# Pacing and hand-over of landed row blocks in the Pool engine's edge-gather loop

A Trainium2 kernel in raw Bass, reviewed for correctness before it was run.

## The reference

~~~python
import numpy as np
import jax
import jax.numpy as jnp
def _softmax(x, axis=-1):
    return jax.nn.softmax(x, axis=axis)
def _gelu(x):
    return jax.nn.gelu(x, approximate=True)
def _silu(x):
    return jax.nn.silu(x)
def _sigmoid(x):
    return jax.nn.sigmoid(x)
def _layernorm(x, axis=-1, eps=1e-05):
    m = jnp.mean(x, axis=axis, keepdims=True)
    v = jnp.var(x, axis=axis, keepdims=True)
    return (x - m) / jnp.sqrt(v + eps)
def _scatter_add(tgt, idx, src, axis=0):
    return tgt.at[idx].add(src)
def _segment_sum(src, seg, n):
    return jax.ops.segment_sum(src, seg, n)
kernel_name = 'mk_gnn_ffn_d2_gnn_r8_eeffc4'
def setup_inputs(seed: int=0):
    np.random.seed(seed)
    _w = jnp.asarray
    def _rec_inputs():
        import jax
        import jax.numpy as jnp
        _gk = jax.random.key(seed)
        x = -0.0003713 + 1 * jax.random.normal(jax.random.fold_in(_gk, 1), (6250, 256), jnp.float32)
        src = jax.random.randint(jax.random.fold_in(_gk, 2), (100000,), 0, 6250, jnp.int32)
        dst = jnp.minimum((6250 * jax.random.uniform(jax.random.fold_in(_gk, 3), (100000,)) ** 2.0).astype(jnp.int32), 49999)
        _o = jnp.argsort(dst, stable=True)
        src = src[_o]
        dst = dst[_o]
        edge_type_16 = jax.random.randint(jax.random.fold_in(_gk, 13), (100000,), 0, 16, jnp.int32)
        return (x, src, dst, edge_type_16)
    x, src, dst, edge_type_16 = _rec_inputs()
    def _L0_gnn_setup():
        import jax, jax.numpy as jnp
        import numpy as np
        N_NODES = 6250
        N_EDGES = 100000
        HDIM = 256
        NUMRELS = 16
        def _gru_cell(x, h, w_ih, w_hh, b_ih, b_hh):
            gi = x @ w_ih.T + b_ih
            gh = h @ w_hh.T + b_hh
            i_r, i_z, i_n = jnp.split(gi, 3, axis=-1)
            h_r, h_z, h_n = jnp.split(gh, 3, axis=-1)
            r = jax.nn.sigmoid(i_r + h_r)
            z = jax.nn.sigmoid(i_z + h_z)
            n = jnp.tanh(i_n + r * h_n)
            return (1.0 - z) * n + z * h
        key = jax.random.key(seed)
        ks = jax.random.split(key, 9)
        h = jax.random.normal(ks[0], (N_NODES, HDIM), dtype=jnp.float32)
        relvectors = jax.random.normal(ks[1], (NUMRELS, HDIM), dtype=jnp.float32)
        s = 1.0 / np.sqrt(HDIM)
        w_ih = jax.random.uniform(ks[2], (3 * HDIM, HDIM), minval=-s, maxval=s, dtype=jnp.float32)
        w_hh = jax.random.uniform(ks[3], (3 * HDIM, HDIM), minval=-s, maxval=s, dtype=jnp.float32)
        b_ih = jax.random.uniform(ks[4], (3 * HDIM,), minval=-s, maxval=s, dtype=jnp.float32)
        b_hh = jax.random.uniform(ks[5], (3 * HDIM,), minval=-s, maxval=s, dtype=jnp.float32)
        edge_src = jax.random.randint(ks[6], (N_EDGES,), 0, N_NODES, dtype=jnp.int32)
        edge_dst = jax.random.randint(ks[7], (N_EDGES,), 0, N_NODES, dtype=jnp.int32)
        edge_rel = jax.random.randint(ks[8], (N_EDGES,), 0, NUMRELS, dtype=jnp.int32)
        return {'h': h, 'relvectors': relvectors, 'w_ih': w_ih, 'w_hh': w_hh, 'b_ih': b_ih, 'b_hh': b_hh, 'edge_src': edge_src, 'edge_dst': edge_dst, 'edge_rel': edge_rel}
    _L0_gnn_all = _L0_gnn_setup()
    _L0_gnn_in = {k: v for k, v in _L0_gnn_all.items() if k in ('relvectors', 'w_ih', 'w_hh', 'b_ih', 'b_hh')}
    del _L0_gnn_all
    def _L0_ffn_setup():
        import jax, jax.numpy as jnp
        import numpy as np
        B, A = (512, 8)
        IN, OUT = (256, 256)
        SH1, SH2 = (256, 128)
        EH1, EH2 = (128, 64)
        E, TOPK = (4, 2)
        def _shared_mlp(x, W1, b1, W2, b2, W3, b3):
            h = jax.nn.relu(x @ W1 + b1)
            h = jax.nn.relu(h @ W2 + b2)
            return h @ W3 + b3
        def _experts_mlp(x, eW1, eb1, eW2, eb2, eW3, eb3):
            h = jax.nn.relu(jnp.einsum('baf,efh->ebah', x, eW1) + eb1[:, None, None, :])
            h = jax.nn.relu(jnp.einsum('ebah,ehg->ebag', h, eW2) + eb2[:, None, None, :])
            o = jnp.einsum('ebag,ego->ebao', h, eW3) + eb3[:, None, None, :]
            return jnp.moveaxis(o, 0, -1)
        key = jax.random.key(seed)
        ks = jax.random.split(key, 16)
        s = 0.05
        return {'x': jax.random.normal(ks[0], (B, A, IN), jnp.float32), 'sW1': jax.random.normal(ks[1], (IN, SH1), jnp.float32) * s, 'sb1': jnp.zeros((SH1,), jnp.float32), 'sW2': jax.random.normal(ks[2], (SH1, SH2), jnp.float32) * s, 'sb2': jnp.zeros((SH2,), jnp.float32), 'sW3': jax.random.normal(ks[3], (SH2, OUT), jnp.float32) * s, 'sb3': jnp.zeros((OUT,), jnp.float32), 'eW1': jax.random.normal(ks[4], (E, IN, EH1), jnp.float32) * s, 'eb1': jnp.zeros((E, EH1), jnp.float32), 'eW2': jax.random.normal(ks[5], (E, EH1, EH2), jnp.float32) * s, 'eb2': jnp.zeros((E, EH2), jnp.float32), 'eW3': jax.random.normal(ks[6], (E, EH2, OUT), jnp.float32) * s, 'eb3': jnp.zeros((E, OUT), jnp.float32), 'gW': jax.random.normal(ks[7], (IN, E), jnp.float32) * s, 'gb': jnp.zeros((E,), jnp.float32)}
    _L0_ffn_all = _L0_ffn_setup()
    _L0_ffn_in = {k: v for k, v in _L0_ffn_all.items() if k in ('sW1', 'sb1', 'sW2', 'sb2', 'sW3', 'sb3', 'eW1', 'eb1', 'eW2', 'eb2', 'eW3', 'eb3', 'gW', 'gb')}
    del _L0_ffn_all
    def _L1_gnn_setup():
        import jax, jax.numpy as jnp
        import numpy as np
        N_NODES = 12500
        N_EDGES = 200000
        IN_DIM = 256
        OUT_DIM = 256
        key = jax.random.key(seed)
        k1, k2, k3 = jax.random.split(key, 3)
        x = jax.random.normal(k1, (N_NODES, IN_DIM), dtype=jnp.float32)
        limit = 0.1 * np.sqrt(6.0 / (IN_DIM + OUT_DIM))
        W = jax.random.uniform(k2, (OUT_DIM, IN_DIM), dtype=jnp.float32, minval=-limit, maxval=limit)
        b = jnp.zeros((OUT_DIM,), dtype=jnp.float32)
        edge_index = jax.random.randint(k3, (2, N_EDGES), 0, N_NODES, dtype=jnp.int64)
        return {'x': x, 'W': W, 'b': b, 'edge_index': edge_index}
    _L1_gnn_all = _L1_gnn_setup()
    _L1_gnn_in = {k: v for k, v in _L1_gnn_all.items() if k in ('W', 'b')}
    del _L1_gnn_all
    def _L1_ffn_setup():
        import jax, jax.numpy as jnp
        import numpy as np
        TOP_K = 2
        LN_EPS = 1e-05
        key = jax.random.key(seed)
        ks = jax.random.split(key, 8)
        B, S, D, E, H = (16, 1024, 256, 8, 1024)
        x = jax.random.normal(ks[0], (B, S, D), dtype=jnp.float32)
        Wr = jax.random.normal(ks[1], (D, E), dtype=jnp.float32) * 0.1
        br = jnp.zeros((E,), dtype=jnp.float32)
        ln_g = jnp.ones((E, D), dtype=jnp.float32)
        ln_b = jnp.zeros((E, D), dtype=jnp.float32)
        W1 = jax.random.normal(ks[2], (E, D, H), dtype=jnp.float32) * (1.0 / np.sqrt(D))
        b1 = jnp.zeros((E, H), dtype=jnp.float32)
        W2 = jax.random.normal(ks[3], (E, H, D), dtype=jnp.float32) * (1.0 / np.sqrt(H))
        b2 = jnp.zeros((E, D), dtype=jnp.float32)
        return {'x': x, 'Wr': Wr, 'br': br, 'ln_g': ln_g, 'ln_b': ln_b, 'W1': W1, 'b1': b1, 'W2': W2, 'b2': b2}
    _L1_ffn_all = _L1_ffn_setup()
    _L1_ffn_in = {k: v for k, v in _L1_ffn_all.items() if k in ('Wr', 'br', 'ln_g', 'ln_b', 'W1', 'b1', 'W2', 'b2')}
    del _L1_ffn_all
    return {'x': x, 'src': src, 'dst': dst, 'edge_type_16': edge_type_16, 'L0_gnn_relvectors': _L0_gnn_in['relvectors'], 'L0_gnn_w_ih': _L0_gnn_in['w_ih'], 'L0_gnn_w_hh': _L0_gnn_in['w_hh'], 'L0_gnn_b_ih': _L0_gnn_in['b_ih'], 'L0_gnn_b_hh': _L0_gnn_in['b_hh'], 'L0_ffn_sW1': _L0_ffn_in['sW1'], 'L0_ffn_sb1': _L0_ffn_in['sb1'], 'L0_ffn_sW2': _L0_ffn_in['sW2'], 'L0_ffn_sb2': _L0_ffn_in['sb2'], 'L0_ffn_sW3': _L0_ffn_in['sW3'], 'L0_ffn_sb3': _L0_ffn_in['sb3'], 'L0_ffn_eW1': _L0_ffn_in['eW1'], 'L0_ffn_eb1': _L0_ffn_in['eb1'], 'L0_ffn_eW2': _L0_ffn_in['eW2'], 'L0_ffn_eb2': _L0_ffn_in['eb2'], 'L0_ffn_eW3': _L0_ffn_in['eW3'], 'L0_ffn_eb3': _L0_ffn_in['eb3'], 'L0_ffn_gW': _L0_ffn_in['gW'], 'L0_ffn_gb': _L0_ffn_in['gb'], 'L1_gnn_W': _L1_gnn_in['W'], 'L1_gnn_b': _L1_gnn_in['b'], 'L1_ffn_Wr': _L1_ffn_in['Wr'], 'L1_ffn_br': _L1_ffn_in['br'], 'L1_ffn_ln_g': _L1_ffn_in['ln_g'], 'L1_ffn_ln_b': _L1_ffn_in['ln_b'], 'L1_ffn_W1': _L1_ffn_in['W1'], 'L1_ffn_b1': _L1_ffn_in['b1'], 'L1_ffn_W2': _L1_ffn_in['W2'], 'L1_ffn_b2': _L1_ffn_in['b2']}
def reference(x, src, dst, edge_type_16, L0_gnn_relvectors, L0_gnn_w_ih, L0_gnn_w_hh, L0_gnn_b_ih, L0_gnn_b_hh, L0_ffn_sW1, L0_ffn_sb1, L0_ffn_sW2, L0_ffn_sb2, L0_ffn_sW3, L0_ffn_sb3, L0_ffn_eW1, L0_ffn_eb1, L0_ffn_eW2, L0_ffn_eb2, L0_ffn_eW3, L0_ffn_eb3, L0_ffn_gW, L0_ffn_gb, L1_gnn_W, L1_gnn_b, L1_ffn_Wr, L1_ffn_br, L1_ffn_ln_g, L1_ffn_ln_b, L1_ffn_W1, L1_ffn_b1, L1_ffn_W2, L1_ffn_b2):
    import jax
    import jax.numpy as jnp
    def _L0_gnn_ref(h, relvectors, w_ih, w_hh, b_ih, b_hh, edge_src, edge_dst, edge_rel):
        import jax, jax.numpy as jnp
        import numpy as np
        N_NODES = 6250
        N_EDGES = 100000
        HDIM = 256
        NUMRELS = 16
        def _gru_cell(x, h, w_ih, w_hh, b_ih, b_hh):
            gi = x @ w_ih.T + b_ih
            gh = h @ w_hh.T + b_hh
            i_r, i_z, i_n = jnp.split(gi, 3, axis=-1)
            h_r, h_z, h_n = jnp.split(gh, 3, axis=-1)
            r = jax.nn.sigmoid(i_r + h_r)
            z = jax.nn.sigmoid(i_z + h_z)
            n = jnp.tanh(i_n + r * h_n)
            return (1.0 - z) * n + z * h
        msg = h[edge_src] + relvectors[edge_rel]
        red = jax.ops.segment_sum(msg, edge_dst, num_segments=h.shape[0])
        return _gru_cell(red, h, w_ih, w_hh, b_ih, b_hh)
    def _L0_ffn_ref(x, sW1, sb1, sW2, sb2, sW3, sb3, eW1, eb1, eW2, eb2, eW3, eb3, gW, gb):
        import jax, jax.numpy as jnp
        import numpy as np
        B, A = (512, 8)
        IN, OUT = (256, 256)
        SH1, SH2 = (256, 128)
        EH1, EH2 = (128, 64)
        E, TOPK = (4, 2)
        def _shared_mlp(x, W1, b1, W2, b2, W3, b3):
            h = jax.nn.relu(x @ W1 + b1)
            h = jax.nn.relu(h @ W2 + b2)
            return h @ W3 + b3
        def _experts_mlp(x, eW1, eb1, eW2, eb2, eW3, eb3):
            h = jax.nn.relu(jnp.einsum('baf,efh->ebah', x, eW1) + eb1[:, None, None, :])
            h = jax.nn.relu(jnp.einsum('ebah,ehg->ebag', h, eW2) + eb2[:, None, None, :])
            o = jnp.einsum('ebag,ego->ebao', h, eW3) + eb3[:, None, None, :]
            return jnp.moveaxis(o, 0, -1)
        all_out = _experts_mlp(x, eW1, eb1, eW2, eb2, eW3, eb3)
        shared = _shared_mlp(x, sW1, sb1, sW2, sb2, sW3, sb3)
        gates = jax.nn.softmax(x @ gW + gb, axis=-1)
        topv, topi = jax.lax.top_k(gates, TOPK)
        topw = jax.nn.softmax(topv, axis=-1)
        sel = jnp.take_along_axis(all_out, topi[:, :, None, :], axis=-1)
        gated = jnp.sum(sel * topw[:, :, None, :], axis=-1)
        return shared + gated
    def _L1_gnn_ref(x, W, b, edge_index):
        import jax, jax.numpy as jnp
        import numpy as np
        N_NODES = 12500
        N_EDGES = 200000
        IN_DIM = 256
        OUT_DIM = 256
        num_nodes = x.shape[0]
        src, tgt = (edge_index[0], edge_index[1])
        xt = jnp.einsum('ni,oi->no', x, W) + b
        out = jax.ops.segment_sum(xt[src], tgt, num_segments=num_nodes)
        deg = jax.ops.segment_sum(jnp.ones_like(tgt, dtype=x.dtype), tgt, num_segments=num_nodes)
        out = out / (deg + 1.0)[:, None]
        return out
    def _L1_ffn_ref(x, Wr, br, ln_g, ln_b, W1, b1, W2, b2):
        import jax, jax.numpy as jnp
        import numpy as np
        TOP_K = 2
        LN_EPS = 1e-05
        B, S, D = x.shape
        N = B * S
        xt = x.reshape(N, D)
        logits = xt @ Wr + br
        probs = jax.nn.softmax(logits, axis=-1)
        top_p, top_idx = jax.lax.top_k(probs, TOP_K)
        weights = top_p / top_p.sum(axis=-1, keepdims=True)
        mu = xt.mean(axis=-1, keepdims=True)
        var = ((xt - mu) ** 2).mean(axis=-1, keepdims=True)
        xn = (xt - mu) * jax.lax.rsqrt(var + LN_EPS)
        xe = xn[None, :, :] * ln_g[:, None, :] + ln_b[:, None, :]
        h = jax.nn.gelu(jnp.einsum('end,edh->enh', xe, W1) + b1[:, None, :], approximate=False)
        y = jnp.einsum('enh,ehd->end', h, W2) + b2[:, None, :]
        y_tok = jnp.transpose(y, (1, 0, 2))
        sel = jnp.take_along_axis(y_tok, top_idx[:, :, None], axis=1)
        out = (weights[:, :, None] * sel).sum(axis=1)
        return out.reshape(B, S, D)
    edge_index = jnp.stack([src, dst])
    x = x + _L0_gnn_ref(_layernorm(x, axis=-1), L0_gnn_relvectors, L0_gnn_w_ih, L0_gnn_w_hh, L0_gnn_b_ih, L0_gnn_b_hh, src, dst, edge_type_16)
    x = x + _L0_ffn_ref(_layernorm(x, axis=-1)[None], L0_ffn_sW1, L0_ffn_sb1, L0_ffn_sW2, L0_ffn_sb2, L0_ffn_sW3, L0_ffn_sb3, L0_ffn_eW1, L0_ffn_eb1, L0_ffn_eW2, L0_ffn_eb2, L0_ffn_eW3, L0_ffn_eb3, L0_ffn_gW, L0_ffn_gb)[0]
    x = x + _L1_gnn_ref(_layernorm(x, axis=-1), L1_gnn_W, L1_gnn_b, edge_index)
    x = x + _L1_ffn_ref(_layernorm(x, axis=-1)[None], L1_ffn_Wr, L1_ffn_br, L1_ffn_ln_g, L1_ffn_ln_b, L1_ffn_W1, L1_ffn_b1, L1_ffn_W2, L1_ffn_b2)[0]
    return x
_drawn_inputs = setup_inputs
def setup_inputs(seed=0):
    import zlib
    import numpy as np
    out = dict(_drawn_inputs(seed))
    spreads = {'L0_ffn_sb1': (0.0, 0.312),
     'L0_ffn_sb2': (0.0, 0.1),
     'L0_ffn_sb3': (0.0, 0.1),
     'L0_ffn_eb1': (0.0, 0.597),
     'L0_ffn_eb2': (0.0, 0.383),
     'L0_ffn_eb3': (0.0, 0.1),
     'L0_ffn_gb': (0.0, 0.415),
     'L1_gnn_b': (0.0, 0.1),
     'L1_ffn_br': (0.0, 0.1),
     'L1_ffn_ln_g': (1.0, 0.2),
     'L1_ffn_ln_b': (0.0, 0.1),
     'L1_ffn_b1': (0.0, 0.1),
     'L1_ffn_b2': (0.0, 0.1)}
    factors = {'L0_gnn_b_ih': 3.516, 'L0_gnn_b_hh': 4.639}
    for name, (base, spread) in spreads.items():
        noise = np.random.default_rng([zlib.crc32(name.encode()), seed]).standard_normal(out[name].shape)
        drawn = base * np.exp(spread * noise) if base else spread * noise
        out[name] = jnp.asarray(drawn.astype(out[name].dtype))
    for name, factor in factors.items():
        out[name] = (out[name] * factor).astype(out[name].dtype)
    return out
~~~

## The kernel before

This version passed the check below.

Parts that the change does not touch are left out, as marked.

~~~python
from contextlib import ExitStack
import concourse.bass as bass
from concourse import mybir
F32 = mybir.dt.float32
F16 = mybir.dt.float16
FR = mybir.dt.float32r
I32 = mybir.dt.int32
ALU = mybir.AluOpType
ACT = mybir.ActivationFunctionType
AX = mybir.AxisListType.X
ds = bass.ds
P = 128
N = 6250
D = 256
C = D // P
NE = 100000
RELS = 16
NT = (N + P - 1) // P
NPAD = NT * P
GW = 4
GROUPS = NT // GW
SIZES = [1] + [GW] * (GROUPS - 1) + [GW // 2] * 2
LAST = len(SIZES) - 1
W = GW * P
EP, EJ = 112, 7
CHUNKS = EP * EJ
U = 4
M = 8
MH = 8
LANDED = 4
BLOCKS = CHUNKS // U
PASS = -(-(BLOCKS + M) // M) * M
SPAN = 1024
KCOLS = (1 + PASS) * U
PARTS = 2
ROW = PARTS * D
PITCH = ROW + 2 * RELS
SCALE = 2048.0
BIG = float(1 << 20)
EPS = 1e-5
H = 1024
HC = H // P
E0 = 4
G_HIGH, G_ONE, G_LOW, G_AGAIN, G_ROWS = 0, 4, 5, 9, 14
E1 = 8
TT = 256
SUB = TT // P
CAP = NPAD + TT
YB = 4
ECOLS = CAP // P
LCOLS = E1 * ECOLS + SUB
TURN_CREDIT = 3
CREDIT = 1
LOOP = "the loop's bounds and the edge windows keep it inside"
def program(nc, a, out):
    assert NT == GROUPS * GW + 1 and EP * EJ * P >= NE and BLOCKS % LANDED == 0 and BLOCKS % 2 == 0 and M == MH and PASS % M == 0
    def narrow(value, low, high):
        return nc.s_assert_within(value, low, high, skip_runtime_bounds_check_because=LOOP)
    with ExitStack() as ctx:
        def sem(name):
            return ctx.enter_context(nc.semaphore(name))
        def sb(name, shape, dt, where=None):
            return (where or ctx).enter_context(nc.sbuf_tensor(name, shape, dt))
        bank = [ctx.enter_context(nc.psum_tensor(f"bank{i}", [P, 512], F32)) for i in range(8)]
        free_after = nc.dram_tensor("free_after", (NT, PASS), I32).ap()
        table1 = nc.dram_tensor("table1", (NPAD, PARTS * D), F16).ap()
        table2 = nc.dram_tensor("table2", (NPAD, PARTS * D), F16).ap()
        normal = nc.dram_tensor("normal", (NPAD, D), F32).ap()
        results = nc.dram_tensor("results", (2 * NPAD + TT, D), F32).ap()
# ... lines 70 to 91 left out
        passes = sb("passes", [1, 1], I32, graph)
        frees = sb("frees", [1, PASS], I32, graph)
        early = sb("early", [1, NT], I32, graph)
        tbase = sb("tbase", [P, NT], F32, graph)
# ... lines 96 to 109 left out
        class Chain:
            def __init__(self, eng, name, per):
                self.eng, self.sem, self.per = eng, sem(name), per
            def begin(self, round_):
                base = round_ * self.per
                self.base, self.n = base if isinstance(base, int) else self.eng.snap(base), 0
            def link(self, instruction):
                self.n += 1
# ... lines 118 to 123 left out
        def size(g):
            return SIZES[g] if isinstance(g, int) else GW
        def first_tile(g):
            return NT - first_window(g) - size(g) if isinstance(g, int) else g * -GW + (NT - 1)
        def slot_of(g, i):
            return size(g) - 1 - i
        def first_window(g):
            return sum(SIZES[:g]) if isinstance(g, int) else g * GW - (GW - 1)
        def ln_stats(dve, chain, var_ready, std_ready, g, w, w0):
            ln_variance(dve, chain, var_ready, w, w0, stats, mean_var)
# ... lines 134 to 152 left out
        def ln_sqrt(act, var_ready, std_ready, g, w, mean_var_=None, stdev_=None, scaled=False):
            mean_var_, stdev_ = mean_var_ or mean_var, stdev_ or stdev
            act.wait_ge(var_ready, g + 1)
            nc.scalar.activation(stdev_[:, 0:w], mean_var_[:, 0:w, 1], ACT.Sqrt, bias=(eps_scaled if scaled else eps)[:, 0:1],
                                 scale=1.0 / SCALE ** 2 if scaled else 1.0).then_inc(std_ready, 1)
        setup = ctx.enter_context(ExitStack())
        weights = {}
# ... lines 160 to 211 left out
        hot_words = onehot[:, :, :].rearrange("p s d -> p (s d)").bitcast(F32)
        upto, upto_i, base_i, free_i = (hot_words[:, k * PASS:(k + 1) * PASS] for k in range(4))
        upto_i, base_i, free_i = (v.bitcast(I32) for v in (upto_i, base_i, free_i))
        at_block = hot_words[:, 4 * PASS:6 * PASS].rearrange("p (k d) -> p k d", d=PASS)
        ring_words = rows[:, :, :].rearrange("p s d -> p (s d)").bitcast(F32)
        wraw = [ring_words[:, j0 * D:j1 * D].rearrange("p (j i) -> p j i", i=D) for j0, j1 in ((0, 6), (6, 12), (12, 14))]
# ... lines 218 to 255 left out
        WEIGHT_LOADS = 30
        with nc.Block() as block:
            @block.sync
            def _(sp):
# ... lines 260 to 275 left out
                def store(g, w, buffers):
                    part_ = buffers[5]
                    sp.wait_ge(s_lo, TURN_CREDIT + 2 * g + (2 if w > 1 else 1))
                    sp.dma_start(table1[ds(g * W, w * P), :].rearrange("(t p) d -> p t d", p=P),
                                 part_[:, 0:w, :]).then_inc(s_out, 16)
# ... lines 281 to 285 left out
            def _(pool):
# ... lines 287 to 290 left out
                nc.gpsimd.iota(iw[4][:, :], pattern=[[0, GW], [1, E1]], base=0, channel_multiplier=0).then_inc(iotas, 1)
                nc.gpsimd.iota(upto_i[:, :], pattern=[[1, PASS]], base=0, channel_multiplier=0).then_inc(iotas, 1)
                nc.gpsimd.iota(base_i[:, :], pattern=[[1, PASS]], base=MH - M + 1, channel_multiplier=PASS).then_inc(iotas, 1)
                nc.gpsimd.iota(place[:, :], pattern=[[2 * P, NT], [1, 2]], base=1, channel_multiplier=2)
                nc.gpsimd.memset(ident[:, :], 0.0).then_inc(consts_ready, 1)
# ... lines 296 to 373 left out
            def _(dve):
# ... lines 375 to 411 left out
                for n in range(3):
                    dst = (dstT, srcT, typeT)[n]
                    c0 = 0 if n == 1 else U
                    view = dst[:, c0:c0 + CHUNKS].rearrange("p (k j) -> p j k", j=EJ)
                    for half in range(2):
                        dve.wait_ge(edges_turned, 2 * n + half + 1)
                        j0, k = (0, 4) if half == 0 else (4, 3)
                        nc.vector.tensor_copy(
                            view[:, j0:j0 + k, :],
# ... lines 421 to 453 left out
                nth = scan(nth, spare_b, ALU.add)
                chain.link(nc.vector.scalar_tensor_tensor(top, nth, float(PASS), last, ALU.mult, ALU.add))
                chain.link(nc.vector.tensor_scalar(top[:, 0:1], top[:, 0:1], 0.0, None, ALU.max))
                top = scan(top, first, ALU.max)
                chain.link(nc.vector.tensor_scalar(last, nth, float(PASS), 1.0, ALU.mult, ALU.subtract))
                chain.link(nc.vector.tensor_tensor(last, last, bump, ALU.mult))
                chain.link(nc.vector.tensor_tensor(top[:, 0:NT - 1], top[:, 0:NT - 1], last[:, 1:NT], ALU.max))
                chain.link(nc.vector.tensor_scalar(top[:, NT - 1:NT], nth[:, NT - 1:NT], float(PASS), float(BLOCKS - 1),
                                                   ALU.mult, ALU.add))
                nc.vector.memset(windows[:, 0:1], 0)
# ... lines 464 to 468 left out
                nc.vector.tensor_scalar(passes[:, :], nth[:, NT - 1:NT], 1.0, None, ALU.add)
                chain.link(nc.vector.tensor_scalar(last, nth, -float(PASS), 1.0, ALU.mult, ALU.add))
                nc.vector.tensor_tensor(windows[:, 2 * NT + 1:3 * NT], last[:, 1:NT], top[:, 0:NT - 1], ALU.add)
                chain.link(nc.vector.tensor_scalar(early[:, :], windows[:, NT:2 * NT], float(MH), None, ALU.min))
                nc.vector.memset(at_block[0:NT, 1, :], 1.0)
                chain.link(nc.vector.tensor_tensor(nth, nth, bump, ALU.subtract))
                chain.link(nc.vector.scalar_tensor_tensor(bump[:, 1:NT], nth[:, 1:NT], -float(PASS), top[:, 0:NT - 1],
                                                          ALU.mult, ALU.add))
                nc.vector.memset(nth[:, 0:1], BIG)
                nc.vector.memset(bump[:, 0:1], BIG).then_inc(col_ready, 1)
                dve.wait_ge(row_ready, 2)
                chain.link(nc.vector.tensor_copy(col[0:NT, 0:2], bank[7][0:NT, 2 * NT:2 * NT + 2]))
                nc.vector.tensor_scalar(on_pass[0:NT, 0, :], upto[0:NT, 0:NT], col[0:NT, 1:2], None, ALU.is_equal)
                nc.vector.tensor_scalar(on_pass[0:NT, 1, :], upto[0:NT, 0:NT], col[0:NT, 1:2], None, ALU.is_gt)
                nc.vector.tensor_scalar(at_block[0:NT, 0, :], upto[0:NT, :], float(M), col[0:NT, 0:1],
                                        ALU.subtract, ALU.is_ge).then_inc(col_ready, 1)
                dve.wait_ge(row_ready, 3)
                nc.vector.tensor_tensor(free_i[0:NT, :], bank[7][0:NT, 2 * P:2 * P + PASS], base_i[0:NT, :],
                                        ALU.add).then_inc(lohi_ready, 1)
                dve.wait_ge(consts_ready, 7)
                def columns(first):
                    return ident[0:G_ROWS, first:first + E0].unsqueeze(2).to_broadcast([G_ROWS, E0, 64])
                nc.vector.tensor_tensor(sel[:, :].rearrange("p (e k) -> p e k", k=64), columns(G_HIGH), columns(G_LOW),
                                        ALU.add)
                nc.vector.tensor_reduce(is_high[:, :], ident[0:G_ROWS, 0:G_AGAIN], AX, ALU.add)
                chain.link(nc.vector.tensor_reduce(is_low[:, :], ident[0:G_ROWS, G_AGAIN:G_ROWS], AX, ALU.add))
                dve.wait_ge(loads_done, 16 * weights["loads"])
                dve.wait_ge(raw_high, 3)
                nc.vector.tensor_tensor(sW3[1][:, :, :], sW3_raw, sW3[0][:, :, :].bitcast(F32), ALU.subtract)
                nc.vector.tensor_tensor(eW3[1][:, :, :], eW3_raw, eW3[0][:, :, :].bitcast(F32), ALU.subtract)
                chain.link(nc.vector.tensor_tensor(b_l3_low, b_l3_raw, b_l3[:, :].bitcast(F32), ALU.subtract))
                chain.link(nc.vector.tensor_scalar(b_l3_low, b_l3_low, is_low[:, 0:1], None, ALU.mult))
                chain.link(nc.vector.scalar_tensor_tensor(b_l3[:, :], b_l3[:, :].bitcast(F32), is_high[:, 0:1], b_l3_low,
                                                          ALU.mult, ALU.add))
                turned = 0
                for dst, blocks in ((wihT, 6), (whhT, 6)):
                    for c in range(C):
                        for j0 in range(0, blocks, 4):
                            k = min(4, blocks - j0)
                            turned += 1
                            dve.wait_ge(raw_high, 3 + turned)
                            o = slice(j0 * P, (j0 + k) * P)
                            nc.vector.tensor_tensor(dst[1][:, c, o], bank[(turned - 1) % 6][:, 0:k * P],
                                                    dst[0][:, c, o].bitcast(F32), ALU.subtract).then_inc(raw_copied, 1)
                for c in range(C):
                    turned += 1
                    dve.wait_ge(raw_turned, turned)
                    nc.vector.tensor_scalar(gcnT[:, c, :], bank[(turned - 1) % 6][:, 0:D], 1.0 / SCALE, None,
                                            ALU.mult).then_inc(raw_copied, 1)
                chain.link(nc.vector.tensor_tensor(brz[:, :], bih[:, 0:4], bhh[:, 0:4], ALU.add))
                chain.end()
                variance_chain, rstd_chain = Chain(dve, "variance_chain", 1), Chain(dve, "rstd_chain", 1)
                dve.wait_ge(x_loaded, 16)
                dve.wait_ge(x_tail_loaded, 16)
                def stages(g, w, buffers):
                    stats_, mean_var_, stdev_, rstd_, h4_, part_ = buffers
                    def variance():
                        variance_chain.begin(g)
                        ln_variance(dve, variance_chain, s_var, w, g * GW, stats_, mean_var_)
                    def normalise():
                        rstd_chain.begin(g)
                        ln_rstd_(dve, rstd_chain, s_std, g, w, stdev_, rstd_)
                        nc.vector.tensor_copy(ln_mean[:, ds(g * GW, w)], mean_var_[:, 0:w, 0])
                        nc.vector.tensor_scalar(ln_rstd[:, ds(g * GW, w)], rstd_[:, 0:w], 1.0 / SCALE, None, ALU.mult)
                        dve.wait_ge(s_hi, TURN_CREDIT + 2 * g - 2)
                        ln_apply(g * GW, w, h4_, mean_var_, rstd_).then_inc(s_h, 1)
                    def first_rest():
                        dve.wait_ge(s_h, g + 1)
                        for half, lo, k in halves(w):
                            dve.wait_ge(s_hi, TURN_CREDIT + 2 * g + half + 1)
                            nc.vector.tensor_tensor(part_[:, lo:lo + k, D:2 * D], h4_[:, lo:lo + k, :],
                                                    part_[:, lo:lo + k, 0:D], ALU.subtract).then_inc(s_lo, 1)
                    return [variance, normalise, first_rest]
                table1_groups(dve, stages)
            @block.tensor
            def _(pe):
                pe.wait_ge(consts_ready, 7)
                for n in range(3):
                    pe.wait_ge(edges_float, n + 1)
                    for half in range(2):
                        j0, k = (0, 4) if half == 0 else (4, 3)
                        for j in range(k):
                            j_ = EJ - 1 - (j0 + j)
                            last = nc.tensor.matmul(bank[2 * n + half][:, j * EP:(j + 1) * EP],
                                                    edge_f[n][0:EP, j_ * P:(j_ + 1) * P], mirror[0:EP, :],
                                                    start=True, stop=True, skip_group_check=True)
                        last.then_inc(edges_turned, 1)
                pe.wait_ge(lohi_ready, 1)
                for n in range(2):
                    last = nc.tensor.transpose(bank[6][0:NT, n * EP:(n + 1) * EP], lohi[0:EP, n, :],
                                               ident[0:EP, 0:EP])
                last.then_inc(lohi_turned, 1)
                pe.wait_ge(col_ready, 1)
                for n in range(2):
                    last = nc.tensor.matmul(bank[7][0:1, n * NT:(n + 1) * NT], col[0:NT, 5 + n:6 + n], ident[0:NT, 0:NT],
                                            start=True, stop=True)
                last.then_inc(row_ready, 1)
                pe.wait_ge(col_ready, 2)
                for n, row in enumerate((3, 4)):
                    last = nc.tensor.matmul(bank[7][0:NT, 2 * NT + n:2 * NT + n + 1], tables[0:1, row, :], ones[0:1, 0:1],
                                            start=True, stop=True)
                last.then_inc(row_ready, 1)
                pe.wait_ge(col_ready, 3)
                for n in range(2):
                    last = nc.tensor.matmul(bank[7][0:NT, 2 * P:2 * P + PASS], on_pass[0:NT, n, :], at_block[0:NT, n, :],
                                            start=n == 0, stop=n == 1)
                last.then_inc(row_ready, 1)
                pe.wait_ge(loads_done, 16 * weights["loads"])
                pe.wait_ge(edges_copied, 6)
                turned = 0
                for n, blocks in enumerate((6, 6, 2)):
                    for c in range(C):
                        for j0 in range(0, blocks, 4):
                            k = min(4, blocks - j0)
                            if turned >= 6:
                                pe.wait_ge(raw_copied, turned - 5)
                            for j in range(k):
                                last = nc.tensor.transpose(bank[turned % 6][:, j * P:(j + 1) * P],
                                                           wraw[n][:, j0 + j, c * P:(c + 1) * P], ident[:, :])
                            last.then_inc(raw_turned, 1)
                            turned += 1
        setup.close()
        class Gather:
            def __init__(self, name, table, with_types):
                self.table, self.with_types = table, with_types
                self.pitch = PITCH if with_types else ROW
                self.landed = [sem(f"{name}_rows_landed{m}") for m in range(LANDED)]
                self.rows_ready = sem(name + "_rows_ready")
                self.frees = sem(name + "_frees")
                self.used = sem(name + "_used")
                self.hot = sem(name + "_onehot_ready")
                self.done = sem(name + "_window_done")
                self.evacuated = sem(name + "_window_evacuated")
        def window_first(eng, t):
            return eng.value_load(windows[0:1, ds(t, 1)], min_val=0, max_val=NT * PASS)
        def ring(eng, n, blocks):
            return narrow(eng.snap((n % blocks) * U), 0, (blocks - 1) * U)
        def pool_chunks(pool, q):
            count = pool.value_load(passes[0:1, 0:1], min_val=1, max_val=NT)
            with pool.Fori(0, count) as p:
                pool.dma_start(frees[:, :], free_after[ds(p, 1), :]).then_inc(q.frees, 16)
                pool.wait_ge(q.frees, p * 16 + 16)
                settled(pool)
                def ready(i, blocks):
                    pool.wait_ge(q.landed[i % LANDED],
                                 p * (BLOCKS // LANDED * 16 * U) + (i // LANDED + 1) * (16 * U))
                    pool.sem_inc(q.rows_ready, blocks)
                def free(i):
                    pool.wait_ge(q.used, pool.value_load(frees[0:1, i:i + 1], min_val=1, max_val=NT * (PASS + 1) + MH))
                    settled(pool)
                free(0)
                for i in range(BLOCKS):
                    for s in range(U):
                        if i % 2 == 1 and s == U // 2:
                            ready(i - 1, 1)
                        k = i * U + s
                        nc.gpsimd.indirect_dma_start(
                            out=rows[:, k % (M * U), 0:ROW], out_offset=None, in_=q.table,
                            in_offset=bass.IndirectOffsetOnAxis(srcT[:, k:k + 1], axis=0)).then_inc(q.landed[i % LANDED], 16)
                    if i + 1 < BLOCKS:
                        free(i + 1)
                    if i % 2 == 1:
                        ready(i, 1 if i < BLOCKS - 1 else 1 + PASS - BLOCKS)
        def dve_onehots(dve, q, t, late):
            if late:
                blocks = dve.value_load(windows[0:1, ds(t + NT, 1)], min_val=1, max_val=PASS + 1)
                with dve.If(blocks > MH):
                    dve_onehots_of(dve, q, t, MH, blocks)
            else:
                dve_onehots_of(dve, q, t, 0, dve.value_load(early[0:1, ds(t, 1)], min_val=1, max_val=MH))
        def dve_onehots_of(dve, q, t, j0, j1):
            opening = window_first(dve, t)
            before = dve.snap(opening + t)
            first = narrow(dve.value_load(windows[0:1, ds(t + 2 * NT, 1)]), 0, PASS)
            base = tbase[:, ds(t, 1)]
            if q.with_types:
                types = rows[:, :, :].rearrange("p s (c r) -> p (s c) r", r=RELS)
            def block_onehots(j):
                n = dve.snap(before + j)
                k = narrow(dve.snap((first + j) * U), 0, KCOLS - U)
                slot = ring(dve, n, MH)
                dve.wait_ge(q.used, n + 1)
                last = nc.vector.scalar_tensor_tensor(
                    onehot[:, ds(slot, U), :], iota_row[:, :].unsqueeze(1).to_broadcast([P, U, P]), base,
                    dstT[:, ds(k, U)].unsqueeze(2).to_broadcast([P, U, P]), ALU.add, ALU.is_equal)
                if q.with_types:
                    first_use = 1 if j0 > 0 or isinstance(t, int) and t == 0 else (j + (MH - 1)) // MH
                    at = dve.snap(ring(dve, dve.snap(opening + j), M) * (PITCH // RELS) + (PITCH // RELS - 1) - first_use)
                    at = narrow(at, 0, ((M - 1) * U + 1) * (PITCH // RELS) - 1)
                    last = nc.vector.tensor_tensor(
                        types[:, ds(at, U, PITCH // RELS), :],
                        iota_row[:, 0:RELS].unsqueeze(1).to_broadcast([P, U, RELS]),
                        typeT[:, ds(k, U)].unsqueeze(2).to_broadcast([P, U, RELS]), ALU.is_equal)
                last.then_inc(q.hot, 1)
            with dve.Fori(j0, j1) as j:
                block_onehots(j)
        def pe_window(pe, q, t, acc):
            first = window_first(pe, t)
            blocks = pe.value_load(windows[0:1, ds(t + NT, 1)], min_val=1, max_val=PASS + 1)
            ring_rows, hots = (ring_[:, :, :].rearrange("p s d -> p (s d)") for ring_ in (rows, onehot))
            width = D + RELS if q.with_types else D
            nc.tensor.matmul(acc[:, 0:width], zlhs, zrhs[:, 0:width], start=True, stop=False, skip_group_check=True)
            with pe.Fori(0, blocks) as j:
                m = pe.snap(first + j)
                n = pe.snap(m + t)
                slot, hot_slot = ring(pe, m, M), ring(pe, n, MH)
                row0 = narrow(pe.snap(slot * q.pitch), 0, (M - 1) * U * q.pitch)
                hot0 = narrow(pe.snap(hot_slot * P), 0, (MH - 1) * U * P)
                pe.wait_ge(q.hot, n + 1)
                pe.wait_ge(q.rows_ready, m + 1)
                for s in range(U):
                    hot = hots[:, ds(hot0 + s * P, P)]
                    for at, cols in ((0, D), (D, width)):
                        last = nc.tensor.matmul(acc[:, 0:cols], hot, ring_rows[:, ds(row0 + (s * q.pitch + at), cols)],
                                                start=False, stop=False, skip_group_check=True)
                last.then_inc(q.used, 1)
            nc.tensor.matmul(acc[:, 0:RELS], zlhs, zrhs[:, 0:RELS], start=False, stop=True,
                             skip_group_check=True).then_inc(q.done, 1)
        def pe_windows(pe, q, g, i, banks):
            t = first_window(g) + i
            only = isinstance(g, int) and g == 0
            if q.with_types and i == GW - 1:
                pe.wait_ge(q.evacuated, first_window(g) + 1)
            if not q.with_types and not (isinstance(t, int) and t < GW):
                pe.wait_ge(q.evacuated, t + 1 - GW)
            if not q.with_types and only:
                i = GW - 1
            pe_window(pe, q, t, banks[i])
        def router_buffers(name, where):
            f = {k: sb(f"{name}_{k}", [P, GW, E1], F32, where) for k in ("lg", "ex", "p", "c", "eq1", "eq2", "p2")}
            f.update({k: sb(f"{name}_{k}", [P, GW], F32, where) for k in ("m", "m1", "m2", "i", "s", "w1", "w2", "e")})
            return f
        def router_logits(f, chain, logits, bias, w, experts):
            lg = f["lg"][:, 0:w, 0:experts]
            chain.link(nc.vector.tensor_tensor(lg, logits.rearrange("p (t e) -> p t e", e=experts),
                                               bias[:, :].unsqueeze(1).to_broadcast([P, w, experts]), ALU.add))
            chain.link(nc.vector.tensor_reduce(f["m"][:, 0:w], lg, AX, ALU.max))
            m = f["m"][:, 0:w].unsqueeze(2).to_broadcast([P, w, experts])
            return nc.vector.tensor_tensor(lg, lg, m, ALU.subtract)
        def router_choice(f, chain, w, experts):
            def wide(v):
                return v[:, 0:w].unsqueeze(2).to_broadcast([P, w, experts])
            ex, p, c, eq1, eq2, p2 = (f[k][:, 0:w, 0:experts] for k in ("ex", "p", "c", "eq1", "eq2", "p2"))
            index = ts_idx[:, 0:w, 0:experts]
            chain.link(nc.vector.tensor_reduce(f["s"][:, 0:w], ex, AX, ALU.add))
            chain.link(nc.vector.reciprocal(f["s"][:, 0:w], f["s"][:, 0:w]))
            chain.link(nc.vector.tensor_tensor(p, ex, wide(f["s"]), ALU.mult))
            for source, m, eq in ((p, f["m1"], eq1), (p2, f["m2"], eq2)):
                chain.link(nc.vector.tensor_reduce(m[:, 0:w], source, AX, ALU.max))
                chain.link(nc.vector.tensor_tensor(c, source, wide(m), ALU.not_equal))
                chain.link(nc.vector.scalar_tensor_tensor(c, c, 16.0, index, ALU.mult, ALU.add))
                chain.link(nc.vector.tensor_reduce(f["i"][:, 0:w], c, AX, ALU.min))
                chain.link(nc.vector.tensor_tensor(eq, index, wide(f["i"]), ALU.is_equal))
                if eq is eq1:
                    chain.link(nc.vector.scalar_tensor_tensor(p2, eq1, -4.0, p, ALU.mult, ALU.add))
        work = sb("work", [P, 10, W], F32, layer0)
        rT, zT, tT, nT, hT = (work[:, j:j + C, :] for j in range(0, 10, C))
        a1T, a2T, t0 = work[:, 0:6, :], work[:, 6:9, :], hT
        red4 = sb("red4", [P, GW, D + RELS], F32, layer0)
        ctT = work[0:RELS, 0, :]
        split_parts = sb("split_parts", [P, 8, W], FR, layer0)
        red_high, red_low, t_high, t_low = (split_parts[:, j:j + C, :] for j in range(0, 8, C))
        a2_high, a2_low = (split_parts[:, j:j + 3, :] for j in range(0, 6, 3))
        gate_rows = sb("gate_rows", [P, GW, 16], FR, layer0)
        gT = split_parts[0:G_ROWS, 6, :]
        deg = sb("deg", [P, GW], F32, layer0)
        f0 = router_buffers("f0", layer0)
        q1 = Gather("g1", table1, True)
        names = ("h4_ready hT_ps ct_ps ct_sb redT_ps hT_high hT_low hT_sb red_high red_low r_ps z_ps in_ps hn_ps r_act z_act t1_done t2_done "
                 "n_act hnew back_ps x1_var x1_std h1_ready h1T_ps h1T_sb gate_ps l1_ps l1_act l2_ps l2_act "
                 "lg_ready ex_ready mm_ready em_ready gates_ready gT_ps gT_sb spread_ps gated l3_ps x2_var x2_std "
                 "h2_ready hi_done lo_done table2_out").split()
        S = {n: sem("d_" + n) for n in names}
        BANKS1 = tuple(bank[b] for b in (5, 6, 7, 5))
        BANKS2 = tuple(bank[4:8])
        L1_BANKS = (4, 0, 3, 1, 4, 0)
        L2_BANKS = (3, 1, 4)
        def per_half(w):
            return 1 if w > 2 else 2
        def pe_d0(pe, g, w):
            pe.wait_ge(S["h4_ready"], g + 1)
            for c in range(C):
                for i in range(w):
                    last = nc.tensor.transpose(bank[c][:, i * P:(i + 1) * P], h4_in[:, i, c * P:(c + 1) * P], ident[:, :])
            last.then_inc(S["hT_ps"], 1)
        def pe_d1(pe, g, w):
            n = w * P
            if isinstance(g, int) and g == 0:
                pe_d0(pe, 0, w)
            if not (isinstance(g, int) and g == 0):
                pe.wait_ge(S["x2_var"], g)
            pe.wait_ge(q1.evacuated, first_window(g) + w)
            for i in range(w):
                last = nc.tensor.transpose(bank[2][0:RELS, i * P:(i + 1) * P], red4[:, i, D:D + RELS], ident[:, :])
            last.then_inc(S["ct_ps"], 1)
            for c in range(C):
                for i in range(w):
                    nc.tensor.matmul(bank[3 + c][:, i * P:(i + 1) * P], red4[:, i, c * P:(c + 1) * P], unscale[:, :],
                                     start=i == 0, stop=False, skip_group_check=True)
            pe.wait_ge(S["ct_sb"], g + 1)
            for c in range(C):
                last = nc.tensor.matmul(bank[3 + c][:, 0:n], relvec[:, c * P:(c + 1) * P], ctT[:, 0:n],
                                        start=False, stop=True, skip_group_check=True)
            last.then_inc(S["redT_ps"], 1)
            def products(acc, o, terms, begin, end, waits=()):
                steps = [(w_half, m_half, k) for w_, m_ in terms
                         for w_half, m_half in ((w_[0], m_[0]), (w_[1], m_[0]), (w_[0], m_[1])) for k in range(C)]
                for at, (w_half, m_half, k) in enumerate(steps):
                    for where, name in waits:
                        if where == at:
                            pe.wait_ge(S[name], g + 1)
                    last = nc.tensor.matmul(acc, w_half[:, k, o:o + P], m_half[:, k, 0:n],
                                            start=begin and at == 0, stop=end and at == len(steps) - 1)
                return last
            hidden, inputs = (whhT, (t_high, t_low)), (wihT, (red_high, red_low))
            for c in range(C):
                b_r, b_z, b_in, b_hn = ((2, 0, 3, 4), (1, 2, 4, 0))[c]
                for gate, b, name in ((0, b_r, "r_ps"), (1, b_z, "z_ps")):
# ... lines 787 to 791 left out
                    products(bank[b][:, 0:n], gate * D + c * P, (hidden, inputs), True, True,
                             waits if c == 0 and gate == 0 else ()).then_inc(S[name], 1)
                if c == 1:
                    pe.wait_ge(S["z_act"], 2 * g + 1)
# ... lines 796 to 800 left out
        def pe_d2(pe, g, w):
# ... lines 802 to 807 left out
            last.then_inc(S["back_ps"], 1)
        def turn(g, w, b0, b1, ready, done, pe):
            pe.wait_ge(S[ready], g + 1)
            for c, b in enumerate((b0, b1)):
                for i in range(w):
                    last = nc.tensor.transpose(bank[b][:, i * P:(i + 1) * P], h4[:, i, c * P:(c + 1) * P], ident[:, :])
            last.then_inc(S[done], 1)
        def pe_d3(pe, g, w):
# ... lines 816 to 824 left out
            for j, b in enumerate(L1_BANKS):
                if j >= 4:
                    pe.wait_ge(S["l1_act"], 6 * g + j - 3)
                for c in range(C):
                    w1 = sW1[:, c, j * P:(j + 1) * P] if j < 2 else eW1[:, j - 2, c, :]
                    last = nc.tensor.matmul(bank[b][:, 0:n], w1, t0[:, c, 0:n], start=c == 0, stop=c == C - 1)
                last.then_inc(S["l1_ps"], 1)
# ... lines 832 to 1142 left out
        X = {n: sem("x_" + n) for n in names}
        SMALL = 4
# ... lines 1145 to 1153 left out
        def first_expert(e):
            return "first_" if isinstance(e, int) and e == 0 else ""
        def load_raw(eng, e):
            for dst, src in expert_loads(0, e)[0]:
# ... lines 1158 to 1165 left out
        def act_split(act, b, e):
            act.wait_ge(X[first_expert(e) + "raw_loaded"], e * 32 if not first_expert(e) else 32)
            nc.scalar.activation(W1_high[b][:, :, :], W1[:, :, :], ACT.Copy).then_inc(X["high_ready"], 1)
            nc.scalar.activation(W2_high[b][:, :, :], W2[:, :, :], ACT.Copy).then_inc(X["high_ready"], 1)
# ... lines 1170 to 1203 left out
        R = {n: sem("r_" + n) for n in names}
# ... lines 1205 to 1297 left out
        def dve_e3(dve, chain, g, w):
# ... lines 1299 to 1315 left out
            if isinstance(g, int) and g == 0:
                dve.wait_ge(R["cols_ready"], 2)
            else:
                dve.wait_ge(R["listed"], first_window(g) * 2)
            for k in range(2 * w):
# ... lines 1321 to 1325 left out
        def evacuate2(dve, g, i):
            t = first_window(g) + i
            tile = first_tile(g) + slot_of(g, i)
            acc = BANKS2[i] if not (isinstance(t, int) and t == 0) else BANKS2[GW - 1]
            dve.wait_ge(q2.done, t + 1)
            if not (isinstance(g, int) and g == 0):
# ... lines 1332 to 1406 left out
        PAIRS = HC // 2
# ... lines 1408 to 1428 left out
        def expert_ready(eng):
            def ready(b, e, pair):
                eng.wait_ge(X["weights_ready"], e * 2 + 2)
                eng.wait_ge(X["first_small_loaded"], 16 * SMALL)
                eng.wait_ge(X["small_loaded"], e * (16 * SMALL) + CREDIT)
            return ready
        def unless_last(eng, b, pair, step):
            if b == 0:
                step()
            else:
                with eng.If(pair < E1 // 2 - 1):
                    step()
# ... lines 1441 to 1650 left out
_INS = ["x", "src", "dst", "edge_type_16", "L0_gnn_relvectors", "L0_gnn_w_ih", "L0_gnn_w_hh", "L0_gnn_b_ih",
# ... lines 1652 to 1655 left out
def kernel(**inputs):
# ... lines 1657 to 1662 left out
    for name in _INS:
        v = _np.ascontiguousarray(inputs[name])
        arrays[f"in_{name}_dram"] = v
        args[name] = nc.dram_tensor(f"in_{name}_dram", v.shape, _mybir.dt.from_np(v.dtype), kind="ExternalInput").ap()
    out = nc.dram_tensor("out_0_dram", (N, D), _mybir.dt.float32, kind="ExternalOutput").ap()
# ... lines 1668 to 1671 left out
~~~

## The change

The Pool loop gathers edge rows in blocks of four indirect DMAs and hands each landed block to TensorE through `rows_ready`. The old loop waited for a whole odd block before it issued anything more, so the gather queue ran empty every second block. The new loop hands the odd block over after the first DMA of the next even block, and before that waits only until three DMAs' worth of completions (`16 * (U - 1)`) have arrived. The queue thus need not run empty every second block, with the same number of DMAs in flight at the peak.

~~~diff
--- before.py
+++ after.py
@@ -615,21 +615,25 @@
                     pool.sem_inc(q.rows_ready, blocks)
                 def free(i):
                     pool.wait_ge(q.used, pool.value_load(frees[0:1, i:i + 1], min_val=1, max_val=NT * (PASS + 1) + MH))
                     settled(pool)
+                def paced(i):
+                    pool.wait_ge(q.landed[i % LANDED],
+                                 p * (BLOCKS // LANDED * 16 * U) + i // LANDED * (16 * U) + 16 * (U - 1))
                 free(0)
                 for i in range(BLOCKS):
                     for s in range(U):
-                        if i % 2 == 1 and s == U // 2:
+                        if i > 0 and s == (U // 2 if i % 2 == 1 else 1):
                             ready(i - 1, 1)
                         k = i * U + s
                         nc.gpsimd.indirect_dma_start(
                             out=rows[:, k % (M * U), 0:ROW], out_offset=None, in_=q.table,
                             in_offset=bass.IndirectOffsetOnAxis(srcT[:, k:k + 1], axis=0)).then_inc(q.landed[i % LANDED], 16)
                     if i + 1 < BLOCKS:
                         free(i + 1)
-                    if i % 2 == 1:
-                        ready(i, 1 if i < BLOCKS - 1 else 1 + PASS - BLOCKS)
+                    if i % 2 == 1 and i + 1 < BLOCKS:
+                        paced(i)
+                ready(BLOCKS - 1, 1 + PASS - BLOCKS)
         def dve_onehots(dve, q, t, late):
             if late:
                 blocks = dve.value_load(windows[0:1, ds(t + NT, 1)], min_val=1, max_val=PASS + 1)
                 with dve.If(blocks > MH):
~~~

## The check

The check is the build for the chip, then a run in the instruction-level simulator with its race detector on. The run must end, and the outputs must be finite and agree with the reference within bounds. The ways it can end:

A. it passes
B. a data race: two accesses to the same memory (SBUF, PSUM or DRAM) that nothing orders, a PSUM bank conflict among them
C. a semaphore race: a wait that different increments can meet, or an increment or clear that is not ordered with a wait and can change what the wait sees
D. deadlock or hang: instructions wait on each other for ever, whether the build finds the cycle, the simulator stops, or the run times out
E. NaN or inf turns up in an output or on the way
F. wrong values: finite, but they differ from the reference by more than the check allows
G. a read of memory that was never written or still holds another tile's data, or an access out of bounds
H. the build refuses the kernel: no space, an operand or instruction that the hardware rules do not allow, or a check of the builder such as low-precision accumulation
I. the chip stops the program with an error

## The review, before the run

Constants: `CHUNKS` = 784, `U` = 4, `BLOCKS` = 196, `LANDED` = 4, `M` = 8, `PASS` = 208. A block adds 4 × 16 = 64 to one of four `landed` semaphores. A pass adds 49 × 64 = 3136 to each, which is the stride of `p` in the waits.

**`rows_ready` counts: safe.** The old loop added 195 single increments and a final 1 + 208 − 196 = 13, which is 208. The new loop calls `ready(i - 1, 1)` for i = 1..195, then `ready(BLOCKS - 1, 1 + PASS - BLOCKS)`. That is again 208, in block order. TensorE's `pe.wait_ge(q.rows_ready, m + 1)` keeps its meaning.

**Data behind `rows_ready`: safe.** `ready` still waits for `(i // LANDED + 1) * (16 * U)`, the full 64 of its block. Block i+4, the next user of that semaphore, is issued later, so no foreign increment can fill the count. `paced` never raises `rows_ready`.

**Ring slots: safe.** Block i+8 reuses block i's slot. Before it is issued, Pool has passed `ready(i, …)` and `free(i + 8)`, which waits on `q.used`. The write-after-write and write-after-read orders are those of the old loop.

**Deadlock: none found.** `free(i + 1)` runs with blocks up to i−1 handed over, for odd and even i, exactly as before. `paced(i)` asks for 48 after all four DMAs of block i have been issued, so it always ends. The one DMA now placed before `ready(i - 1, 1)` in an even block needs only `free(i)`, which was passed earlier.

**Queue depth: safe.** The peak is still six: four of an even block and two of the odd one. After `paced`, at most a DMA's worth of completions is outstanding, or pieces of several DMAs adding up to that.

**Pass boundary: safe.** The last `ready` stands after the block loop and inside `Fori`, so nothing is in flight on a `landed` semaphore when p advances.

**Values, shapes, indices: unchanged.** The same 784 gathers go to the same slots with the same index columns. No arithmetic, dtype or uninitialised read is touched.

**The doubtful place: `paced`.** Take i = 1, p = 0. Four DMAs, each with `.then_inc(q.landed[1], 16)`, may all be in flight. `ready(0, 1)` between them waits on `landed[0]` and says nothing about these. The wait is `landed[1] >= 0 + 0 + 48`, and 64 will arrive. Any three of the four can meet it, or partial completions of all four.

No line orders the four increments among themselves. The Trainium skill's page "DMA: Bandwidth & Descriptors" says that an intermediate semaphore value does not tell which bytes landed, and that DMAs through one engine are not ordered in completion. The fourth DMA's increment is also unordered with the wait itself.

The old code had no such wait here: every `landed` threshold was the sum of everything issued on that semaphore. The visible DMA waits elsewhere follow the same habit. `loads_done` is waited at `16 * weights["loads"]`. `x_loaded` and `x_tail_loaded` are separate semaphores though DVE waits for them back to back. `raw_loaded` and `small_loaded` have their own `first_` semaphores.

The author's defence would be that `paced` guards no memory, because `ready(i, 1)` follows with the full count before TensorE is told. That closes a data race and wrong values. It does not make the wait determinate, and a detector that judges semaphores rather than only memory would object at the first odd block.

The remaining doubt is whether the detector treats DMAs of one Pool queue as completing in issue order. In that case 48 means the first three DMAs, and the version passes.

The least trust belongs to `i // LANDED * (16 * U) + 16 * (U - 1)`.

Chances: A 29%, B 4%, C 59%, D 3%, E 0.5%, F 2%, G 1%, H 1%, I 0.5%.

Forecast: C

## The result

The version failed with a semaphore race.

~~~text
SemaphoreRace: Pool (I-806) waits for semaphore $130 g1_rows_landed1 >= 48, which can be met by Pool (I-775) (incremented it to 16), Pool (I-778) (incremented it to 32), Pool (I-787) (incremented it to 48) and also by Pool (I-778) (incremented it to 32), Pool (I-787) (incremented it to 48), Pool (I-790) (incremented it to 64): on hardware the wait may pass after either.
~~~

## The repair

A later version passed the same check. Against the failing version:

~~~diff
--- before.py
+++ after.py
@@ -587,57 +587,61 @@
                                                            wraw[n][:, j0 + j, c * P:(c + 1) * P], ident[:, :])
                             last.then_inc(raw_turned, 1)
                             turned += 1
         setup.close()
         class Gather:
             def __init__(self, name, table, with_types):
                 self.table, self.with_types = table, with_types
                 self.pitch = PITCH if with_types else ROW
                 self.landed = [sem(f"{name}_rows_landed{m}") for m in range(LANDED)]
+                self.last_landed = [sem(f"{name}_last_row_landed{m}") for m in range(2)]
                 self.rows_ready = sem(name + "_rows_ready")
                 self.frees = sem(name + "_frees")
                 self.used = sem(name + "_used")
                 self.hot = sem(name + "_onehot_ready")
                 self.done = sem(name + "_window_done")
                 self.evacuated = sem(name + "_window_evacuated")
         def window_first(eng, t):
             return eng.value_load(windows[0:1, ds(t, 1)], min_val=0, max_val=NT * PASS)
         def ring(eng, n, blocks):
             return narrow(eng.snap((n % blocks) * U), 0, (blocks - 1) * U)
         def pool_chunks(pool, q):
             count = pool.value_load(passes[0:1, 0:1], min_val=1, max_val=NT)
             with pool.Fori(0, count) as p:
                 pool.dma_start(frees[:, :], free_after[ds(p, 1), :]).then_inc(q.frees, 16)
                 pool.wait_ge(q.frees, p * 16 + 16)
                 settled(pool)
+                def landed_but_last(i):
+                    share = 16 * U if i % 2 == 0 else 16 * (U - 1)
+                    pool.wait_ge(q.landed[i % LANDED], p * (BLOCKS // LANDED * share) + (i // LANDED + 1) * share)
+                    settled(pool)
                 def ready(i, blocks):
-                    pool.wait_ge(q.landed[i % LANDED],
-                                 p * (BLOCKS // LANDED * 16 * U) + (i // LANDED + 1) * (16 * U))
+                    landed_but_last(i)
+                    if i % 2 == 1:
+                        pool.wait_ge(q.last_landed[i // 2 % 2], p * (BLOCKS // LANDED * 16) + (i // LANDED + 1) * 16)
                     pool.sem_inc(q.rows_ready, blocks)
                 def free(i):
                     pool.wait_ge(q.used, pool.value_load(frees[0:1, i:i + 1], min_val=1, max_val=NT * (PASS + 1) + MH))
                     settled(pool)
-                def paced(i):
-                    pool.wait_ge(q.landed[i % LANDED],
-                                 p * (BLOCKS // LANDED * 16 * U) + i // LANDED * (16 * U) + 16 * (U - 1))
                 free(0)
                 for i in range(BLOCKS):
                     for s in range(U):
                         if i > 0 and s == (U // 2 if i % 2 == 1 else 1):
                             ready(i - 1, 1)
                         k = i * U + s
+                        landing = q.last_landed[i // 2 % 2] if i % 2 == 1 and s == U - 1 else q.landed[i % LANDED]
                         nc.gpsimd.indirect_dma_start(
                             out=rows[:, k % (M * U), 0:ROW], out_offset=None, in_=q.table,
-                            in_offset=bass.IndirectOffsetOnAxis(srcT[:, k:k + 1], axis=0)).then_inc(q.landed[i % LANDED], 16)
+                            in_offset=bass.IndirectOffsetOnAxis(srcT[:, k:k + 1], axis=0)).then_inc(landing, 16)
                     if i + 1 < BLOCKS:
                         free(i + 1)
                     if i % 2 == 1 and i + 1 < BLOCKS:
-                        paced(i)
+                        landed_but_last(i)
                 ready(BLOCKS - 1, 1 + PASS - BLOCKS)
         def dve_onehots(dve, q, t, late):
             if late:
                 blocks = dve.value_load(windows[0:1, ds(t + NT, 1)], min_val=1, max_val=PASS + 1)
                 with dve.If(blocks > MH):
                     dve_onehots_of(dve, q, t, MH, blocks)
             else:
                 dve_onehots_of(dve, q, t, 0, dve.value_load(early[0:1, ds(t, 1)], min_val=1, max_val=MH))
         def dve_onehots_of(dve, q, t, j0, j1):
~~~

## Which parts matter

Each of these was run through the same check:

- only the part of the repair at lines 596 to 596 (from `self.rows_ready = sem(name + "_rows_ready")`) of the failing version: failed with a semaphore race, as before
- the repair without its part at lines 619 to 621 (from `def paced(i):`) of the failing version: passed the check
- the repair without its part at lines 628 to 630 (from `nc.gpsimd.indirect_dma_start(`) of the failing version: failed with a semaphore race, as before

## Why

The fault is the wait added by `paced`: `i // LANDED * (16 * U) + 16 * (U - 1)`, called after all four DMAs of an odd block have been issued. In this version all four carry `.then_inc(q.landed[i % LANDED], 16)` on the same semaphore.

**Which trip.** The message names `g1_rows_landed1 >= 48`. The threshold is p × 3136 + (i // 4) × 64 + 48, with i % 4 = 1. It equals 48 only for p = 0 and i = 1, so this is the first odd block of the first pass. Block 1 issues s = 0 and 1, then runs `ready(0, 1)`, then issues s = 2 and 3. `free(2)` and `paced(1)` follow.

**Why two answers.** The semaphore starts at 0 and has four increments of 16 in flight, 64 in all. A wait for 48 can be met by any three of them, or by partial completions of all four. The tool lists I-775, I-778, I-787 as one set and I-778, I-787, I-790 as the other. The second set leaves out the earliest of the four.

No line orders the four completions among themselves. `ready(0, 1)` waits on `landed[0]`, not on this semaphore. The checker therefore does not take DMAs issued from one engine as finishing in issue order.

The full wait in `ready(i, 1)` comes later and asks for 64, so only one set can meet it. It does not make the earlier wait determinate.

**What the repair does.** The last DMA of each odd block moves to its own semaphore: `landing = q.last_landed[i // 2 % 2] if i % 2 == 1 and s == U - 1 else q.landed[i % LANDED]`.

An odd block now adds exactly 48 to `landed`, and `share` is `16 * (U - 1)` for odd blocks. `landed_but_last(i)` thus waits for the sum of everything issued so far on its semaphore, and only one set can reach it. The fourth DMA is covered in `ready` by the wait on `last_landed`.

The counts close over a pass. There are 98 odd blocks, 49 per `last_landed` semaphore, so each gains 49 × 16 = 784, which is `BLOCKS // LANDED * 16`. The next DMA on a given `last_landed` belongs to block i+4. It is issued after `ready(i, …)` has passed.

This is a cure, not a way to quiet the tool. The pacing wait now means that the first three DMAs have landed, where before it meant any 48 engine completions.

**What the runs of parts decide.**
- Adding only the `last_landed` semaphores failed as before, since nothing used them.
- The repair without the changed `then_inc` failed with a semaphore race as before. Within this repair, routing the fourth increment elsewhere is therefore necessary. The message of that run is not printed.
- Leaving the unused `paced` definition in place passed, so deleting it is tidying.

The repair keeps the moved hand-over (`s == (U // 2 if i % 2 == 1 else 1)`), the place of the pacing wait and the last `ready` after the block loop. None of these is the fault.

**Not settled.** The body of `settled` is left out, and no run isolates the `settled(pool)` added in `landed_but_last`. Whether it is needed is open. The new odd-block share must go with the rerouting by arithmetic: with 48 increments per odd block, the old threshold of 64 for block 1 could not be met before block 5 is issued, which waits behind it (not run).

## On a chip

Wrong values are unlikely: `ready(i, 1)` still waits for the full 64 before `rows_ready` rises, and `paced` guards no memory in the code shown, so only the moment of pacing would vary. The ambiguity itself is real, because the Trainium skill's page "DMA: Bandwidth & Descriptors" says that a partial semaphore value does not tell which bytes have landed. No chip run is shown.

## The review in hindsight

The review forecast C and named the wait that the tool reported. The deciding step was "Any three of the four can meet it, or partial completions of all four", worked out for i = 1 and p = 0 with `landed[1] >= 0 + 0 + 48`. That is the trip and the threshold in the message.

It also kept two questions apart. `ready(i, 1)` closes the data race and the wrong values, and yet does not make the wait determinate. Comparing with the old thresholds, each the sum of everything issued on its semaphore, was the check that generalises. The repair restores exactly that property.

It left 29% on a pass, on the possibility that the detector takes the DMAs of one queue as completing in issue order. The skill statement it had already cited, that such DMAs are not ordered in completion, spoke against that order on the chip, though it says nothing of the detector. The message settles it: one of the two sets leaves out the first DMA. The review's clearing of the `rows_ready` counts, the ring slots and the pass boundary is consistent with the repair, which keeps that structure and passes.

## What to carry to other kernels

When a change adds a wait on a DMA semaphore, add up every increment that may have been issued on it by the time the wait passes, those of finished DMAs included. If the threshold is less than that sum and nothing orders the completions that can fill it, different completions can meet the wait; here the checker rejected it even though the wait guarded no data. To wait for some DMAs of a batch, give the others a semaphore of their own, so that each threshold equals everything issued on its semaphore, carry the new per-block count through every wait and loop stride, and wait on both semaphores before the data is handed on.
